# A change to a kernel

A Trainium2 kernel in raw Bass. Each change is traced through the code before it is run; then its result is given, and at the end why.

## The inputs

From the reference program:

~~~python
kernel_name = 'mk_decoder_postln_d1_seqx_r8_77d78c'
~~~

The reference program's inputs, by name, type and shape:

~~~text
x: float32 [64, 128, 128]
ctx_1024: float32 [64, 77, 128]
L0_attn_W_in: float32 [128, 512]
L0_attn_conv_w: float32 [256, 4]
L0_attn_conv_b: float32 [256]
L0_attn_W_x: float32 [256, 96]
L0_attn_W_dt: float32 [64, 256]
L0_attn_b_dt: float32 [256]
L0_attn_A_log: float32 [256, 16]
L0_attn_D: float32 [256]
L0_attn_W_out: float32 [256, 128]
L0_xattn_Wq: float32 [128, 128]
L0_xattn_Wk: float32 [128, 128]
L0_xattn_Wv: float32 [128, 128]
L0_xattn_gru_wih: float32 [384, 128]
L0_xattn_gru_whh: float32 [384, 128]
L0_xattn_gru_bih: float32 [384]
L0_xattn_gru_bhh: float32 [384]
L0_xattn_slot_norm_w: float32 [128]
L0_xattn_input_norm_w: float32 [128]
L0_ffn_Wr: float32 [128, 8]
L0_ffn_br: float32 [8]
L0_ffn_W1: float32 [8, 128, 512]
L0_ffn_W2: float32 [8, 512, 128]
~~~

## The kernel

This version passes the check below. Parts that the changes do not touch are left out, as marked.

~~~python
from contextlib import ExitStack
import concourse.bass as bass
from concourse import mybir
ALU = mybir.AluOpType
ACT = mybir.ActivationFunctionType
F32 = mybir.dt.float32
BF16 = mybir.dt.bfloat16
I32 = mybir.dt.int32
AX_X = mybir.AxisListType.X
P = 128
GB = 4
T = GB * P
# ... lines 13 to 21 left out
def need(eng, sem, value):
    if isinstance(value, int) and value <= 0:
        return
    eng.wait_ge(sem, value)
# ... lines 26 to 75 left out
def mamba_stage(nc, t, sb, psum, sem, x1T, ident, made, NG, NS, C, R):
# ... lines 77 to 81 left out
    RING = 4
# ... lines 83 to 148 left out
    z_full = sem("z_full")
# ... lines 150 to 337 left out
    def _(act):
# ... lines 339 to 376 left out
        def gates(g):
            act.preload_act_table_set("silu_and_others")
            need(act, yz_ready, g)
            for c in range(C):
                act.wait_ge(z_full, after(C, c, g))
# ... lines 382 to 525 left out
    def _(pe):
# ... lines 527 to 557 left out
        def fill_z(g, c, last):
# ... lines 559 to 564 left out
            pe.matmul(ps_misc[BANK[f"z{c}"]][:], w_in[:, (C + c) * P:(C + c + 1) * P], x_slot(g), start=True, stop=True).then_inc(z_full, 1)
# ... lines 566 to 658 left out
ITERS = 3
def slot_stage(nc, t, sb, psum, sem, x1T, ident, made, xs, pieces, base, base_start, e_index, NG):
# ... lines 661 to 663 left out
    RING = 8
# ... lines 665 to 673 left out
    units = [(q * FOUR + k, j) for q in range(NG // FOUR) for j in range(ITERS) for k in range(FOUR)]
    place_of = {unit: n for n, unit in enumerate(units)}
    N = len(units)
    ROUND = FOUR * ITERS
    ready = {}
    for g in range(NG):
        spread = 2 * (g % FOUR) if g < NG - FOUR else 0
        ready[place_of[g, ITERS - 1] + 3 + spread] = g
# ... lines 682 to 687 left out
    vw = sb("vw", [M, RING, GB, 3 * P])
# ... lines 689 to 729 left out
    which = [sb(f"which{k}", [P, GB]) for k in range(2)]
# ... lines 731 to 740 left out
    ps_z = psum("ps_z", [P, T])
    ps_hn = psum("ps_hn", [P, T])
    ps_xn = psum("ps_xn", [P, T])
# ... lines 744 to 764 left out
    z_full = sem("slot_z_full")
    xn_full = sem("xn_full")
# ... lines 767 to 773 left out
    z_read = sem("z_read")
# ... lines 775 to 781 left out
    weighed = sem("weighed")
    reset_done = sem("reset_done")
    pre_done = sem("pre_done")
# ... lines 785 to 794 left out
    labels_made = sem("labels_made")
    dest_cast = sem("dest_cast")
    padded = sem("padded")
    spare_padded = sem("spare_padded")
    ctx_loaded = [sem(f"ctx_loaded{k}") for k in range(2)]
    ctx_sumsq = [sem(f"ctx_sumsq{k}") for k in range(2)]
    ctx_root = [sem(f"ctx_root{k}") for k in range(2)]
    kq_loaded = [sem(f"kq_loaded{k}") for k in range(RING)]
    vw_loaded = [sem(f"vw_loaded{k}") for k in range(RING)]
    passed2 = [sem(f"passed2_{k}") for k in range(2)]
    def ev(names, name, n):
        return after(len(names), names.index(name), n)
    def live(n):
        return 0 <= n < N
    def post(n, late):
        return ready.get(n - late)
    def h_in(n):
        g, j = units[n]
        return x1T[:, g * T:(g + 1) * T] if j == 0 else h[g % RING][:]
    def wait_h(eng, n):
        g, j = units[n]
        if j > 0:
            eng.wait_ge(state_made, ev(STATE, "h", place_of[g, j - 1]))
    def columns(ap, b):
        return ap[:, b * P:(b + 1) * P]
    def root_at(g):
        return g - 1 if g < FOUR else (g // FOUR - 1) * ROUND + ITERS * (g % FOUR) + 1
    def ctx_parts(n):
        for g in range(2, NG):
            if n == max(0, root_at(g) - 2):
                yield g, range(0, 2)
            if n == max(0, root_at(g) - 1):
                yield g, range(2, GB)
    def ctx_roots(n):
        for g in range(2, NG):
            if n == root_at(g):
                yield g
    block = nc.Block()
    blk = block.__enter__()
    @blk.sync
    def _(sp):
        sp.wait_ge(kq_stored, 16 * NG)
        sp.wait_ge(vw_stored, 32 * NG)
        def load_ctx(g):
            need(sp, ctx_sumsq[g % 2], g // 2 * GB)
            sp.dma_start(ctx[:, g % 2], t["ctx_1024"][g * GB:(g + 1) * GB].rearrange("b m d -> m b d")).then_inc(ctx_loaded[g % 2], 16)
        def load_kq(g):
            sp.dma_start(kq[:, g % RING], kq_rows[g]).then_inc(kq_loaded[g % RING], 16)
        def load_vw(g):
            sp.dma_start(vw[:, g % RING], vw_rows[g].rearrange("(b m) f -> m b f", m=M)).then_inc(vw_loaded[g % RING], 16)
        load_kq(0)
        load_ctx(0)
        for dst, src in [
            (w_r[:], t["L0_ffn_Wr"]),
            (bih[:], t["L0_xattn_gru_bih"].rearrange("(j p) -> p j", p=P)),
            (bhh[:], t["L0_xattn_gru_bhh"].rearrange("(j p) -> p j", p=P)),
            (b_r[:], t["L0_ffn_br"].rearrange("(o e) -> o e", o=1).broadcast_to([P, NE])),
        ]:
            sp.dma_start(dst, src, allow_slow_non_contiguous=True).then_inc(w_in_place, 16)
        load_kq(1)
        load_ctx(1)
        load_vw(0)
        for g in range(2, FOUR):
            load_kq(g)
            load_vw(g - 1)
        load_ctx(2)
        load_ctx(3)
        load_vw(FOUR - 1)
        pad = pad_rows[:].rearrange("p r d -> p (r d)").rearrange("p (o x) -> p o x", o=1)
        def clear_page(q):
            sp.dma_start(xs_pages[bass.ds(q, 1)].rearrange("q p e x -> p (q e) x"), pad.broadcast_to([P, NE, PER * XROW])).then_inc(padded, 16)
        sp.wait_ge(const2, 18)
        sp.dma_start(xs_spare, pad.broadcast_to([P, 2, PER * XROW])).then_inc(spare_padded, 16)
        clear_page(0)
        for g in range(FOUR, RING):
            load_ctx(g)
            load_kq(g)
            load_vw(g)
        sp.wait_ge(spare_padded, 16)
        sp.wait_ge(padded, 16)
# ... lines 875 to 881 stand in the diff
                q = g // 2 - 2
                sp.wait_ge(padded, q * 16)
                clear_page(q)
        for q in range(NQ - 2, NQ):
            sp.wait_ge(padded, q * 16)
            clear_page(q)
    @blk.gpsimd
    def _(pool):
        pool.memset(ones[:], 1.0).then_inc(const2, 1)
        pool.memset(mean_one[:], 1.0 / P).then_inc(const2, 1)
        pool.memset(m_half[:], -0.5).then_inc(const2, 1)
        pool.memset(carry[:], 1.0).then_inc(const2, 1)
        pool.memset(pad_rows[:], 0.0).then_inc(const2, 1)
        pool.iota(e_index[:], pattern=[[1, NE]], base=0, channel_multiplier=0, allow_small_or_imprecise_dtypes=True).then_inc(const2, 1)
        pool.iota(base[:], pattern=[[CAP, NE]], base=0, channel_multiplier=0, allow_small_or_imprecise_dtypes=True).then_inc(const2, 1)
        pool.iota(base_start[:], pattern=[[CAP, NE]], base=0, channel_multiplier=0, allow_small_or_imprecise_dtypes=True).then_inc(const2, 1)
        for k in range(2):
            pool.iota(ids[:, k], pattern=[[P, GB]], base=k * T, channel_multiplier=1, allow_small_or_imprecise_dtypes=True).then_inc(const2, 1)
        pool.memset(not_after[:], 0.0).then_inc(const2, 1)
        for k in range(2):
            pool.memset(ex[k][:], 1.0).then_inc(const2, 1)
            pool.memset(rse[k][:], RMS_EPS).then_inc(const2, 1)
        pool.wait_ge(const2, 15)
        pool.memset(carry[:, :, 0:1], 0.0).then_inc(const2, 1)
        pool.memset(pad_rows[:, :, P + 1:P + 2], NOWHERE).then_inc(const2, 1)
        pool.affine_select(out=not_after[:], in_=not_after[:], compare_op=ALU.is_gt, fill=-1.0, base=0,
                           pattern=[[1, P]], channel_multiplier=-1).then_inc(const2, 1)
        pool.wait_ge(const2, 18)
        def root_ctx(g):
            k, turn = g % 2, g // 2
            hold(pool, ctx_sumsq[k], turn * GB + GB, passed2[1])
            if g >= RING:
                hold(pool, weighed, place_of[g - RING, ITERS - 1] + 1, passed2[1])
            pool.tensor_scalar_add(ctx_r[:, g % RING], ctx_ss[:, k], RMS_EPS).then_inc(ctx_root[k], 1)
            hold(pool, ctx_root[k], 2 * turn + 1, passed2[1])
            pool.tensor_tensor(ctx_r[:, g % RING], ctx_r[:, g % RING], m_half[0:M], ALU.pow).then_inc(ctx_root[k], 1)
        def root(n):
            pool.wait_ge(meaned, n + 1)
            pool.tensor_tensor(rs[n % 2][:], ms[n % 2][:], m_half[:], ALU.pow).then_inc(rooted, 1)
        def halve(n):
            wait_h(pool, n)
            need(pool, state_made, ev(STATE, "keep", n - 2))
            pool.tensor_scalar(half[n % 2][:], h_in(n), 0.5, None, ALU.mult).then_inc(halved, 1)
        def residual(g):
            hold(pool, state_made, ev(STATE, "h", place_of[g, ITERS - 1]), passed2[1])
            need(pool, u_full, 2 * (g - 2) + 2)
            pool.tensor_tensor(res2[g % 2][:], h[g % RING][:], x1T[:, g * T:(g + 1) * T], ALU.add).then_inc(summed, 1)
        def over_e(ap):
            return ap.rearrange("p (b o) -> p b o", o=1).broadcast_to([P, GB, NE])
        def logits(g):
            k = g % 2
            hold(pool, moments_made, ev(MOMENTS, "mv", g), passed2[1])
            pool.tensor_scalar_add(rstd2[k][:], mv2[k][:, :, 1], LN_EPS).then_inc(logits_made, 1)
            hold(pool, logits_made, ev(LOGITS, "veps", g), passed2[1])
            need(pool, routed, g - 1)
            pool.tensor_tensor(rstd2[k][:], rstd2[k][:], m_half[:], ALU.pow).then_inc(logits_made, 1)
            hold(pool, logits_made, ev(LOGITS, "rstd", g), passed2[1])
            pool.tensor_tensor(lg[k][:], tok[k][:, :, P:], over_e(rstd2[k][:]), ALU.mult).then_inc(logits_made, 1)
            hold(pool, logits_made, ev(LOGITS, "scaled", g), passed2[1])
            pool.tensor_tensor(lg[k][:], lg[k][:], b_r[:].rearrange("p (o e) -> p o e", o=1).broadcast_to([P, GB, NE]), ALU.add).then_inc(logits_made, 1)
        def normed(g):
            k = g % 2
            hold(pool, scattered[k], 16 * GB * (g // 2), passed2[1])
            for b in range(GB):
                ins = pool.tensor_scalar(row[k][:, b, 0:P], tok[k][:, b, 0:P], mv2[k][:, b, 0:1], rstd2[k][:, b:b + 1], ALU.subtract, ALU.mult)
            ins.then_inc(rows_done, 1)
        def labels(g):
            k = g % 2
            hold(pool, choice_made, ev(CHOICE, "top", g), passed2[1])
            pool.tensor_scalar(row[k][:, :, P], top[k][:], 0.5, 0.5, ALU.mult, ALU.add).then_inc(labels_made, 1)
            pool.tensor_copy(row[k][:, :, P + 1], ids[:, k]).then_inc(labels_made, 1)
            hold(pool, labels_made, ev(LABELS, "id", g), passed2[1])
            pool.tensor_scalar_add(ids[:, k], ids[:, k], float(2 * T)).then_inc(labels_made, 1)
        def last_labels(g):
            k = g % 2
            hold(pool, choice_made, ev(CHOICE, "top", g), passed2[1])
            hold(pool, scattered[k], 16 * GB * (NQ - 1), passed2[1])
            pool.tensor_scalar(row[k][:, :, P], top[k][:], 0.5, 0.5, ALU.mult, ALU.add).then_inc(last_rows[k], 1)
            pool.tensor_copy(row[k][:, :, P + 1], ids[:, k]).then_inc(last_rows[k], 1)
        def scatter(g):
            k = g % 2
            hold(pool, ranks_made, ev(RANKS, "dest_f", g), passed2[1])
            pool.tensor_copy(dest[k][:], dest_f[k][:]).then_inc(dest_cast, 1)
            hold(pool, padded, (g // 2) * 16 + 16, passed2[1])
            hold(pool, dest_cast, g + 1, passed2[1])
            for b in range(GB):
                pool.indirect_dma_start(xs, bass.IndirectOffsetOnAxis(ap=dest[k][:, b:b + 1], axis=0), row[k][:, b, :], None).then_inc(scattered[k], 16)
        for n in range(LAST):
            if live(n):
                root(n)
            if n == 0:
                root_ctx(0)
                root_ctx(1)
            if live(n - 2):
                halve(n - 2)
            g = post(n, 0)
            if g is not None and g < NG - 1:
                residual(g)
            g = post(n, 6)
            if g is not None and g < NG - 2:
                scatter(g)
            g = post(n, 4)
            if g is not None and g < NG - 2:
                normed(g)
            g = post(n, 2)
            if g is not None:
                logits(g)
            g = post(n, 5)
            if g is not None:
                labels(g) if g < NG - 2 else last_labels(g)
            for g in ctx_roots(n):
                root_ctx(g)
        pool.wait_ge(padded, NQ * 16)
    @blk.scalar
    def _(act):
        def sum_ctx(g, batches):
            k, turn = g % 2, g // 2
            act.wait_ge(ctx_loaded[k], 16 * turn + 16)
            need(act, ctx_root[k], 2 * turn)
            for b in batches:
                act.activation(ctx_sq[:, k, b], ctx[:, k, b], ACT.Square, scale=SCALE, accum_out=ctx_ss[:, k, b:b + 1]).then_inc(ctx_sumsq[k], 1)
        def square(n):
            wait_h(act, n)
            need(act, ssq_full, n - 1)
            act.activation(sq[n % 2][:], h_in(n), ACT.Square).then_inc(squared, 1)
        def copy_scores(n):
            act.wait_ge(scores_full, n + 1)
            act.copy(sc[n % 2][:], ps_s[0:M]).then_inc(scored, 1)
        def exps(n):
            g, j = units[n]
            p = n % 2
            act.wait_ge(maxima_made, ev(MAXIMA, "nmx", n))
            for b in range(GB):
                act.activation(ex[p][0:M, b * P:(b + 1) * P], sc[p][:, b * P:(b + 1) * P], ACT.Exp,
                               bias=nmx[p][:, b:b + 1], scale=ctx_r[:, g % RING, b:b + 1], accum_out=se[p][:, b:b + 1]).then_inc(exped, 1)
        def gate_hn(n):
            act.wait_ge(hn_full, n + 1)
            need(act, reset_done, n)
            act.activation(hnb[:], ps_hn[:], ACT.Identity, bias=bias[:, 2:3], scale=0.5).then_inc(hn_read, 1)
        def gate_r(n):
            act.wait_ge(r_full, n + 1)
            act.activation(tr[:], ps_r[:], ACT.Tanh, bias=bias[:, 0:1], scale=0.5).then_inc(r_read, 1)
        def gate_z(n):
            act.wait_ge(z_full, n + 1)
            need(act, state_made, ev(STATE, "mix", n - 1))
            act.activation(tz[:], ps_z[:], ACT.Tanh, bias=bias[:, 1:2], scale=0.5).then_inc(z_read, 1)
        def gate_new(n):
            act.wait_ge(pre_done, n + 1)
            act.activation(nn[:], pre[:], ACT.Tanh, bias=bih[:, 2:3]).then_inc(new_read, 1)
        def read_u(g, part):
            act.wait_ge(u_full, 2 * g + part + 1)
            need(act, rows_done, g - 1)
            act.copy(tok[g % 2][:, 2 * part:2 * part + 2].rearrange("p b d -> p (b d)"), ps_u[:, 0:2 * (P + NE)]).then_inc(u_read, 1)
        def route_tanh(g):
            act.wait_ge(logits_made, ev(LOGITS, "logits", g))
            need(act, choice_made, ev(CHOICE, "less", g - 2))
            act.activation(route[g % 2][:], lg[g % 2][:], ACT.Tanh, scale=0.5).then_inc(routed, 1)
        square(0)
        sum_ctx(0, range(GB))
        sum_ctx(1, range(GB))
# ... lines 1042 to 1049 stand in the diff
                gate_hn(n - 2)
                gate_r(n - 2)
            g = post(n, 1)
            if g is not None:
                read_u(g, 0)
            if live(n + 1):
                square(n + 1)
# ... lines 1057 to 1062 stand in the diff
            g = post(n, 3)
            if g is not None:
                route_tanh(g)
            for g, batches in ctx_parts(n):
                sum_ctx(g, batches)
    @blk.vector
    def _(dve):
        def mean_sq(n):
            dve.wait_ge(ssq_full, n + 1)
            dve.tensor_scalar_add(ms[n % 2][:], ps_d[:, 0:GB], RMS_EPS).then_inc(meaned, 1)
        def maxima(n):
            g, j = units[n]
            p = n % 2
            dve.wait_ge(scored, n + 1)
            dve.wait_ge(spread_full, n + 1)
            dve.tensor_tensor(sc[p][:], sc[p][:], ps_rs[0:M], ALU.mult).then_inc(maxima_made, 1)
            hold(dve, maxima_made, ev(MAXIMA, "s", n), passed2[0])
            dve.reduce_max(mx[p][:], sc[p][:].rearrange("m (b s) -> m b s", b=GB), AX_X).then_inc(maxima_made, 1)
            dve.wait_ge(maxima_made, ev(MAXIMA, "mx", n))
            if j == 0:
                hold(dve, ctx_root[g % 2], 2 * (g // 2) + 2, passed2[0])
            dve.scalar_tensor_tensor(nmx[p][:], mx[p][:], -1.0, ctx_r[:, g % RING], ALU.mult, ALU.mult).then_inc(maxima_made, 1)
        def normaliser(n):
            g, j = units[n]
            p = n % 2
            dve.wait_ge(exped, n * GB + GB)
            dve.reciprocal(rse[p][0:M], se[p][:]).then_inc(inverse_made, 1)
            dve.wait_ge(inverse_made, ev(INVERSE, "rse", n))
            dve.tensor_tensor(rser[p][:], rse[p][0:M], ctx_r[:, g % RING], ALU.mult).then_inc(inverse_made, 1)
        def denominators(n):
            dve.wait_ge(den_full, n + 1)
            dve.reciprocal(rdn[n % 2][:], ps_d[:, 0:GB]).then_inc(shared, 1)
        def weights(n):
            p = n % 2
            dve.wait_ge(share_full, n + 1)
            dve.wait_ge(inverse_made, ev(INVERSE, "rser", n))
            for b in range(GB):
                s = slice(b * P, (b + 1) * P)
                ins = dve.scalar_tensor_tensor(at[p][:, s], ex[p][0:M, s], rser[p][:, b:b + 1], ps_d[0:M, s], ALU.mult, ALU.mult)
            ins.then_inc(weighed, 1)
        def reset(n):
            dve.wait_ge(hn_read, n + 1)
            dve.wait_ge(r_read, n + 1)
            dve.scalar_tensor_tensor(rh[:], tr[:], 1.0, hnb[:], ALU.add, ALU.mult).then_inc(reset_done, 1)
        def new_in(n):
            dve.wait_ge(reset_done, n + 1)
            dve.wait_ge(xn_full, n + 1)
            dve.tensor_tensor(pre[:], rh[:], ps_xn[:], ALU.add).then_inc(pre_done, 1)
        def kept(n):
            dve.wait_ge(z_read, n + 1)
            dve.wait_ge(halved, n + 1)
            dve.scalar_tensor_tensor(keep[:], tz[:], 1.0, half[n % 2][:], ALU.add, ALU.mult).then_inc(state_made, 1)
        def mixed(n):
            dve.wait_ge(new_read, n + 1)
            dve.scalar_tensor_tensor(mix[:], tz[:], 1.0, nn[:], ALU.subtract, ALU.mult).then_inc(state_made, 1)
        def new_h(n):
            g, j = units[n]
            dve.wait_ge(state_made, ev(STATE, "mix", n))
            if j == 0:
                need(dve, summed, g - RING + 1)
            dve.scalar_tensor_tensor(h[g % RING][:], mix[:], -0.5, keep[:], ALU.mult, ALU.add).then_inc(state_made, 1)
        def last_residual(g):
            dve.wait_ge(u_full, 2 * (g - 2) + 2)
            dve.wait_ge(state_made, ev(STATE, "h", place_of[g, ITERS - 1]))
            dve.tensor_tensor(res2[g % 2][:], h[g % RING][:], x1T[:, g * T:(g + 1) * T], ALU.add).then_inc(last_summed, 1)
        def statistics(g):
            k = g % 2
            dve.wait_ge(u_read, 2 * g + 2)
            for b in range(GB):
                ins = dve.bn_stats(stats2[k][:, b], tok[k][:, b, 0:P])
            ins.then_inc(moments_made, 1)
            hold(dve, moments_made, ev(MOMENTS, "stats", g), passed2[0])
            for b in range(GB):
                ins = dve.bn_aggr(mv2[k][:, b], stats2[k][:, b])
            ins.then_inc(moments_made, 1)
        def over_e(ap):
            return ap.rearrange("p (b o) -> p b o", o=1).broadcast_to([P, GB, NE])
        def over_b(ap):
            return ap.rearrange("p (o e) -> p o e", o=1).broadcast_to([P, GB, NE])
        def last_norm(g):
            k = g % 2
            dve.wait_ge(logits_made, ev(LOGITS, "rstd", g))
            dve.wait_ge(scattered[k], 16 * GB * (NQ - 1))
            for b in range(GB):
                ins = dve.tensor_scalar(row[k][:, b, 0:P], tok[k][:, b, 0:P], mv2[k][:, b, 0:1], rstd2[k][:, b:b + 1], ALU.subtract, ALU.mult)
            ins.then_inc(last_rows[k], 1)
        def highest(g):
            k = g % 2
            dve.wait_ge(routed, g + 1)
            need(dve, labels_made, ev(LABELS, "gate", g - 2))
            dve.reduce_max(top[k][:], route[k][:], AX_X).then_inc(choice_made, 1)
            hold(dve, choice_made, ev(CHOICE, "top", g), passed2[0])
            dve.tensor_tensor(cand[k][:], route[k][:], over_e(top[k][:]), ALU.is_lt).then_inc(choice_made, 1)
            hold(dve, choice_made, ev(CHOICE, "less", g), passed2[0])
            dve.scalar_tensor_tensor(cand[k][:], cand[k][:], float(NE), over_b(e_index[:]), ALU.mult, ALU.add).then_inc(choice_made, 1)
            hold(dve, choice_made, ev(CHOICE, "cand", g), passed2[0])
            dve.tensor_reduce(which[k][:], cand[k][:], AX_X, ALU.min).then_inc(choice_made, 1)
        def chosen_expert(g):
            k = g % 2
            hold(dve, choice_made, ev(CHOICE, "which", g), passed2[0])
            dve.tensor_tensor(hot[k][:].rearrange("p e b -> p b e"), over_b(e_index[:]), over_e(which[k][:]), ALU.is_equal).then_inc(choice_made, 1)
            flat = "p e b -> p (e b)"
            hold(dve, choice_made, ev(CHOICE, "hot", g), passed2[0])
            dve.tensor_tensor_scan(upto[k][:].rearrange(flat), carry[:].rearrange(flat), hot[k][:].rearrange(flat), 0.0, ALU.mult, ALU.add).then_inc(choice_made, 1)
        def ranks(g):
            k, n = g % 2, NE * GB
            ranked = ps_u[:, COUNT_AT:COUNT_AT + n].rearrange("p (e b) -> p e b", b=GB)
            dve.wait_ge(counted, g + 1)
            need(dve, dest_cast, g - 1)
            dve.tensor_tensor(place[k][:], ranked, base[:].rearrange("p (e o) -> p e o", o=1).broadcast_to([P, NE, GB]), ALU.add).then_inc(ranks_made, 1)
            hold(dve, ranks_made, ev(RANKS, "based", g), passed2[0])
            dve.tensor_tensor(base[:], base[:], ps_u[:, COUNT_AT + n:COUNT_AT + n + NE], ALU.add).then_inc(ranks_made, 1)
        def destinations(g):
            k = g % 2
            hold(dve, ranks_made, ev(RANKS, "base", g), passed2[0])
            dve.tensor_tensor(place[k][:], place[k][:], hot[k][:], ALU.mult).then_inc(ranks_made, 1)
            hold(dve, ranks_made, ev(RANKS, "chosen", g), passed2[0])
            dve.tensor_reduce(dest_f[k][:], place[k][:].rearrange("p e b -> p b e"), AX_X, ALU.add).then_inc(ranks_made, 1)
            if g >= NG - 2:
                dve.wait_ge(ranks_made, ev(RANKS, "dest_f", g))
                dve.sem_inc(last_dest[k], 1)
        dve.wait_ge(w_in_place, 16 * 4)
        dve.tensor_tensor(bias[:, 0:2], bih[:, 0:2], bhh[:, 0:2], ALU.add).then_inc(prep_v, 1)
        dve.wait_ge(prep_v, 1)
        dve.tensor_scalar_mul(bias[:, 0:2], bias[:, 0:2], 0.5).then_inc(prep_v, 1)
        dve.tensor_scalar_mul(bias[:, 2:3], bhh[:, 2:3], 0.5).then_inc(prep_v, 1)
        dve.tensor_copy(w_rows[:, 0:P], ident[:]).then_inc(prep_v, 1)
        dve.wait_ge(prep_pe, 1)
        dve.scalar_tensor_tensor(w_rows[:, P:], ps_u[:, 0:NE], -1.0 / P, w_r[:], ALU.mult, ALU.add).then_inc(prep_v, 1)
        dve.wait_ge(const2, 18)
        for n in range(LAST):
            if live(n):
                mean_sq(n)
            g = post(n, 2)
            if g is not None:
                statistics(g)
            if live(n - 3):
                kept(n - 3)
                mixed(n - 3)
                new_h(n - 3)
                if units[n - 3] == (NG - 1, ITERS - 1):
                    last_residual(NG - 1)
            if live(n):
                maxima(n)
            if live(n - 1):
# ... lines 1208 to 1213 stand in the diff
            if g is not None:
                highest(g)
                chosen_expert(g)
                if g >= NG - 2:
                    last_norm(g)
            g = post(n, 5)
            if g is not None:
                ranks(g)
# ... lines 1222 to 1229 stand in the diff
        made_counts = [0]
        def make_u(g, part):
            k = g % 2
            need(pe, u_read, made_u[0])
            need(pe, ranks_made, ev(RANKS, "base", made_counts[0] - 1))
            if g < NG - 1:
                pe.wait_ge(summed, g + 1)
            else:
                pe.wait_ge(last_summed, 1)
            for b in range(2 * part, 2 * part + 2):
                at_col = (b % 2) * (P + NE)
                ins = pe.matmul(ps_u[:, at_col:at_col + P + NE], res2[k][:, b * P:(b + 1) * P], w_rows[:], start=True, stop=True)
            ins.then_inc(u_full, 1)
            made_u[0] += 1
        def count(g):
            k, n = g % 2, NE * GB
            need(pe, u_read, made_u[0])
            need(pe, ranks_made, ev(RANKS, "base", made_counts[0] - 1))
            pe.wait_ge(choice_made, ev(CHOICE, "upto", g))
            ranked = ps_u[:, COUNT_AT:COUNT_AT + n]
            pe.matmul(ranked, not_after[:], hot[k][:].rearrange("p e b -> p (e b)"), start=True, stop=False, skip_group_check=True)
            pe.matmul(ranked, ones[:], upto[k][:].rearrange("p e b -> p (e b)"), start=False, stop=True, skip_group_check=True)
            pe.matmul(ps_u[:, COUNT_AT + n:COUNT_AT + n + NE], ones[:], upto[k][:, :, GB - 1], start=True, stop=True).then_inc(counted, 1)
            made_counts[0] += 1
        def ssq(n):
            pe.wait_ge(squared, n + 1)
            need(pe, weighed, n - 1)
            for b in range(GB):
                ins = pe.matmul(ps_d[:, b:b + 1], columns(sq[n % 2], b), mean_one[:], start=True, stop=True)
            ins.then_inc(ssq_full, 1)
        def scores(n):
            g, j = units[n]
            need(pe, scored, n)
            if j == 0:
                pe.wait_ge(kq_loaded[g % RING], 16 * (g // RING) + 16)
            for b in range(GB):
                ins = pe.matmul(ps_s[0:M, b * P:(b + 1) * P], kq[:, g % RING, b * M:(b + 1) * M], columns(h_in(n), b), start=True, stop=True)
            ins.then_inc(scores_full, 1)
        def root_spread(n):
            pe.wait_ge(rooted, n + 1)
            need(pe, maxima_made, ev(MAXIMA, "s", n - 1))
            for b in range(GB):
                ins = pe.transpose(ps_rs[0:M, b * P:(b + 1) * P], rs[n % 2][:, b:b + 1].broadcast_to([P, M]), ident[:])
            ins.then_inc(spread_full, 1)
        def den(n):
            p = n % 2
            pe.wait_ge(inverse_made, ev(INVERSE, "rse", n))
            pe.wait_ge(meaned, min(n + 2, N))
            for b in range(GB):
                ins = pe.matmul(ps_d[:, b:b + 1], columns(ex[p], b), rse[p][:, b:b + 1], start=True, stop=True)
            ins.then_inc(den_full, 1)
        def den_spread(n):
            pe.wait_ge(shared, n + 1)
            for b in range(GB):
                ins = pe.transpose(ps_d[0:M, b * P:(b + 1) * P], rdn[n % 2][:, b:b + 1].broadcast_to([P, M]), ident[:])
            ins.then_inc(share_full, 1)
        def gate_hn(n):
            need(pe, hn_read, n)
            pe.matmul(ps_hn[:], whhT[:, 2 * P:], h_in(n), start=True, stop=True).then_inc(hn_full, 1)
        def gate_h(n, k, bank, read):
            need(pe, read, n)
            pe.matmul(bank[:], whhT[:, k * P:(k + 1) * P], h_in(n), start=True, stop=False, skip_group_check=True)
        def gate_x(n, k, bank, full, adds):
            g, j = units[n]
            if j == 0 and k == 0:
                pe.wait_ge(vw_loaded[g % RING], 16 * (g // RING) + 16)
            pe.wait_ge(weighed, n + 1)
            for b in range(GB):
                ins = pe.matmul(bank[:, b * P:(b + 1) * P], vw[:, g % RING, b, k * P:(k + 1) * P], at[n % 2][:, b * P:(b + 1) * P],
                                start=not adds, stop=not adds or b == GB - 1, skip_group_check=True)
            ins.then_inc(full, 1)
        pe.wait_ge(const2, 2)
        ssq(0)
        scores(0)
        pe.wait_ge(const2, 18)
        pe.wait_ge(w_in_place, 16 * 4)
        pe.matmul(ps_u[:, 0:NE], ones[:], w_r[:], start=True, stop=True).then_inc(prep_pe, 1)
        for n in range(LAST):
            if live(n - 2):
                gate_hn(n - 2)
                gate_h(n - 2, 0, ps_r, r_read)
                gate_x(n - 2, 0, ps_r, r_full, True)
            if live(n):
                root_spread(n)
# ... lines 1314 to 1320 stand in the diff
                    pe.wait_ge(prep_v, 5)
                make_u(g, 0)
# ... lines 1323 to 1331 stand in the diff
            if g is not None:
                count(g)
            if live(n + 1):
                ssq(n + 1)
                scores(n + 1)
    block.__exit__(None, None, None)
def expert_stage(nc, t, sb, psum, sem, ident, xs, pieces, base, base_start, e_index, out):
    NE = t["L0_ffn_Wr"].shape[1]
    FF = t["L0_ffn_W1"].shape[2]
    FC = FF // P
    B = out.shape[0]
    NQ = B // (2 * GB)
    NT = B * P
    NJ = (NT + NE * (ROWS - 1)) // ROWS
    HALVES = ROWS // P
    NBUF = 6
    PEEL = 9
    row, dest_f, dest, scattered, last_dest, last_rows = pieces
    assert NBUF % 2 == 0 and (NJ - PEEL) % NBUF == 0 and PEEL % 2 == 1 and PEEL >= NBUF and FC == 4
    w1 = sb("w1", [P, NBUF, FF])
    w2 = sb("w2", [P, NBUF, FC, P])
    xrow = sb("xrow", [P, NBUF, HALVES, XROW])
    xcol = sb("xcol", [P, 2, ROWS])
    act_h = sb("act_h", [P, 2, FC, ROWS])
    total = sb("total", [P, NBUF, HALVES, P])
    target = sb("target", [P, NBUF, HALVES], I32)
    orow = sb("orow", [P, NBUF, HALVES, P])
    stats3 = sb("stats3", [P, NBUF, HALVES, 6])
    mv3 = sb("mv3", [P, NBUF, HALVES, 2])
    veps3 = sb("veps3", [P, NBUF, HALVES])
    rstd3 = sb("rstd3", [P, NBUF, HALVES])
    shift3 = sb("shift3", [P, NBUF, HALVES])
    m_half3 = sb("m_half3", [P, 2, HALVES])
    all_ones = sb("all_ones", [P, NE])
    j_index = sb("j_index", [P, NJ])
    count_f = sb("count_f", [P, NE])
    count_i = sb("count_i", [P, NE], I32)
    tiles = sb("tiles", [P, NE])
    tiles_end = sb("tiles_end", [P, NE])
    offset = sb("offset", [P, NE])
    ended = sb("ended", [P, NJ, NE])
    tile_e = sb("tile_e", [P, NJ])
    owner = sb("owner", [P, NJ, NE])
    tile_row = sb("tile_row", [P, NJ])
    expert = sb("expert", [P, NJ], I32)
    first_row = sb("first_row", [P, NJ], I32)
    ps_t = [psum(f"ps_t{k}", [P, T]) for k in range(2)]
    ps_h = [[psum(f"ps_h{k}{m}", [P, T]) for m in range(2)] for k in range(2)]
    ps_yy = [psum(f"ps_yy{k}", [P, T]) for k in range(2)]
    const3 = sem("const3")
    step = sem("step")
    rows_in = [sem(f"rows_in{k}") for k in range(NBUF)]
    weights_in = [sem(f"weights_in{k}") for k in range(NBUF)]
    xcol_full = sem("xcol_full")
    xcol_read = sem("xcol_read")
    h_full = sem("h_full")
    h_act = sem("h_act")
    y_full = sem("y_full")
    summed = sem("summed")
    stats_done = sem("stats_done")
    aggr_done = sem("aggr_done")
    veps_done = sem("veps_done")
    rooted3 = sem("rooted3")
    shifted = sem("shifted")
    row_done = sem("row_done")
    out_stored = [sem(f"out_stored{k}") for k in range(NBUF)]
    passed3 = sem("passed3")
    N_STEPS = 15
    AHEAD = 3
    out_rows = out.rearrange("b l d -> (b l) d")
    block = nc.Block()
    blk = block.__enter__()
    def over_tiles(eng, tile, tail):
        for j in range(PEEL):
            tile(j, j % NBUF, j // NBUF, j // 2)
        with eng.Fori(0, (NJ - PEEL) // NBUF) as i:
            for k in range(NBUF):
                j = PEEL + k
                tile(i * NBUF + j, j % NBUF, i + j // NBUF, i * (NBUF // 2) + j // 2)
        for j in range(NJ, NJ + tail):
# ... lines 1412 to 1615 left out
~~~

## The check

Each version is built for the chip and then run in the instruction-level simulator with its race detector on. The run must end, and the outputs must be finite and agree with the reference within bounds. A version can fail by a data race, a semaphore race, a deadlock, NaN or inf, wrong values, a read of memory that it has not written, or a refusal by the build. The simulator fills memory that was never written with NaN and refuses most reads of bytes that still belong to an earlier tile.

## Change 1, to the kernel above

~~~diff
--- before.py
+++ after.py
@@ -875,7 +875,7 @@
         clear_page(1)
         for g in range(RING, NG):
             load_ctx(g)
-            sp.wait_ge(xn_full, place_of[g - RING, ITERS - 1] + 1)
+            sp.wait_ge(z_full, place_of[g - RING, ITERS - 1] + 1)
             load_kq(g)
             load_vw(g)
             if g % 2:
@@ -1042,8 +1042,6 @@
         act.wait_ge(prep_v, 5)
         act.wait_ge(const2, 18)
         for n in range(LAST):
-            if live(n - 3):
-                gate_new(n - 3)
             if live(n):
                 copy_scores(n)
             if live(n - 2):
@@ -1057,6 +1055,7 @@
             if live(n):
                 exps(n)
             if live(n - 2):
+                gate_new(n - 2)
                 gate_z(n - 2)
             if g is not None:
                 read_u(g, 1)
@@ -1208,6 +1207,7 @@
                 denominators(n - 1)
             if live(n - 2):
                 reset(n - 2)
+                new_in(n - 2)
             if live(n - 1):
                 weights(n - 1)
             g = post(n, 4)
@@ -1222,8 +1222,6 @@
                 destinations(g)
             if live(n):
                 normaliser(n)
-            if live(n - 2):
-                new_in(n - 2)
     @blk.tensor
     def _(pe):
         made_u = [0]
@@ -1314,7 +1312,8 @@
             if live(n - 1):
                 den(n - 1)
             if live(n - 2):
-                gate_h(n - 2, 1, ps_z, z_read)
+                need(pe, pre_done, n - 2)
+                gate_x(n - 2, 2, ps_xn, xn_full, False)
             g = post(n, 1)
             if g is not None:
                 if g == 0:
@@ -1323,9 +1322,8 @@
             if live(n - 1):
                 den_spread(n - 1)
             if live(n - 2):
+                gate_h(n - 2, 1, ps_z, z_read)
                 gate_x(n - 2, 1, ps_z, z_full, True)
-                need(pe, pre_done, n - 2)
-                gate_x(n - 2, 2, ps_xn, xn_full, False)
             if g is not None:
                 make_u(g, 1)
             g = post(n, 4)
~~~

### Trace

1. The hunks in order.
 - SP: the reload of `kq`/`vw` slot `g % RING` waits on `z_full` instead of `xn_full`, same value.
 - ACT: `gate_new(n - 3)` leaves the loop head. `gate_new(n - 2)` is placed after `exps(n)`, before `gate_z(n - 2)`; it touches `pre`, `nn`, `pre_done`, `new_read`.
 - DVE: `new_in(n - 2)` moves from the loop tail to just after `reset(n - 2)`; it touches `rh`, `ps_xn`, `pre`.
 - PE: the `pre_done` wait and `gate_x(.., 2, ps_xn, ..)` move up to follow `den`. `gate_h(.., 1, ps_z, ..)` moves down, after `den_spread` and next to `gate_x(.., 1, ps_z, ..)`.

2. SP reload. For g=8 the value is place_of[0,2]+1 = 9. `z_full` is the local `sem("slot_z_full")`, one increment per unit, from the last `gate_x`. Could `vw` still be read for k=2? In the new PE order k=0, k=2 and k=1 are issued, and z is last. The Trainium skill (TensorE) states that matmuls start and complete in program order, so `z_full` ≥ 9 covers xn, and also the earlier `scores(8)` reads of `kq`. With the old semaphore z would have escaped; the swap matches the reorder.

3. One middle trip, n=5, m=3. PE: hn(3), r(3), root_spread(5), den(4), wait `pre_done` ≥ 3, xn(3), den_spread(4), h_z(3), x_z(3). DVE: kept/mixed/new_h(2), maxima(5), denominators(4), reset(3), new_in(3), weights(4), normaliser(5). ACT: copy_scores(5), gate_hn/r(3), square(6), exps(5), gate_new(3), gate_z(3).

4. Does this trip cycle? xn(3) needs `weighed` ≥ 4, from weights(3) on trip 4, and `pre_done` ≥ 3, from new_in(2) on trip 4. new_in(3) needs `xn_full` ≥ 4, which PE reaches after den(4); den needs `meaned` ≥ 6 from mean_sq(5), at the DVE trip's head. reset(3) needs ACT's gate_hn/r(3), before exps. weights(4) needs den_spread(4), which needs `shared` from denominators(4), already ahead. gate_z(3) needs mix(2), at DVE's head. mixed(2) needs gate_new(2), now on ACT trip 4. No cycle.

5. `pre`: could new_in(3) overwrite it while gate_new(2) reads? mixed(2) earlier in the DVE trip waits `new_read` ≥ 3. Closed. `rh`: reset(3) also follows that wait, and gate_new(2) itself waited for `pre_done` ≥ 3. The new read of `rh` straight behind reset has `dve.wait_ge(reset_done, n + 1)`.

6. `nn`: could the earlier gate_new(3) overwrite it under mixed(2)? gate_new(3) waits `pre_done` ≥ 4; new_in(3) is behind new_h(2), whose `wait_ge(state_made, ev(STATE, "mix", n))` means mix(2) finished. Closed.

7. `at[p]`: weights(4) writes at[0], read by gate_x(2, ·). The last reader is now z(2). kept(2), ahead of weights(4), waits `z_read` ≥ 3, hence `z_full` ≥ 3, hence all three gate_x(2) groups. Closed.

8. `h` is updated in place. The late `gate_h(n, 1)` reads `h_in(n)`; new_h(n) follows kept(n), which waits `z_read`, behind that same z group. Closed.

9. PSUM. `ps_xn` is rewritten only after `pre_done` ≥ m, so its VectorE read is over. `ps_z` opens with start=True after `z_read` ≥ m, then `gate_x` adds with start=False; only ps_z's own matmuls enter that tensor between. The xn group uses start=True per 128 disjoint columns with nothing to accumulate, so clearing the bits loses nothing.

10. First trips: for m=0 `need(pe, pre_done, 0)` returns; vw_loaded is waited for by k=0, still first. `const2` and bias waits precede the loop.

11. Last quad, with offsets from its first unit: do `make_u` waits collide with new_in? Ready trips are 11, 12, 13, 14, and the previous quad's last count is on PE trip 12, its ranks on DVE trip 13. PE trip 13 make_u(·,0) waits for those ranks; DVE now puts new_in(11) before ranks. new_in(11) needs xn(11), which PE issues before make_u. ACT's gate_hn/r(11) precede its read_u wait. Ranks then runs, make_u proceeds, z(11) and gate_z(11) follow. Had xn stayed after make_u this would cycle; it does not. Trip 14 runs kept/mixed(11), and gate_new(11) was on trip 13. Earlier quads have make_u on trips 0, 3, 6, 9 mod 12 and ranks on 1, 4, 7, 10: no clash.

12. Weighing: no fault is found. The riskiest points are the slot reload, closed by in-order matmul completion with z last, and the trip-13 chain, closed by xn standing ahead of `make_u(g, 0)`. `hold` and `LAST` are unseen; no changed unit runs later than before. The forecast is a pass.

Verdict before the run: it passes the check (chance of passing: 93 in 100).

### Result

The version passed the check. It also gave the right result on a Trainium2 chip.

## Why change 1 passed

A near version failed with a data race:

~~~text
RaceCondition: Single-core race (core 0)
WRITE(vw) without proper synchronization with prior op READ(vw) which is PE instruction #1377, but this WRITE is only synchronized with PE instructions through #1371. The current op is SDMA packets on HWDGE queue of SP (qSPDynamicHW) engines 0,1,2,3,4,5,6,7,8,9,10 (#401 on engine 0).
Prior Instruction I-14142 :  PE Matmult wait:S[weighed]>=9 out=[dt.float32@ps_z_set:[[512, 128], [1, 128]]] in=[dt.float32@at0_set:[[512, 77], [1, 128]], dt.float32@vw_set+128:[[12288, 77], [1, 128]]] start_tensor_calc=False stop_tensor_calc=False tile_size=(128, 128) tile_position=(0, 0) 
[cut]
~~~

From that version to this one:

~~~diff
--- before.py
+++ after.py
@@ -876,5 +876,5 @@
         for g in range(RING, NG):
             load_ctx(g)
-            sp.wait_ge(xn_full, place_of[g - RING, ITERS - 1] + 1)
+            sp.wait_ge(z_full, place_of[g - RING, ITERS - 1] + 1)
             load_kq(g)
             load_vw(g)
~~~

The riskiest point is the reload of `vw` slot `g % RING`. PE now issues `gate_x(n - 2, 2, ps_xn, xn_full, False)` before `den_spread`, and `gate_x(n - 2, 1, ps_z, z_full, True)` after it, so the z group reads the slot last. `sp.wait_ge(z_full, place_of[g - RING, ITERS - 1] + 1)` is 9 for g = 8. It covers the xn reads too, since the Trainium skill's TensorE page has matmuls completing in program order.

The near version waited on `xn_full`. Its message names a `vw` write unsynchronised with a PE read that waits `S[weighed]>=9`, goes to `ps_z`, reads `vw_set+128` and has start false. That is unit 8, k = 1, b = 0.

The ids fit. If #1371 is the last xn matmul of unit 8, four transposes of `den_spread(9)` and one `gate_h` follow, which makes the first z matmul #1377. The rule, from code and message, is that a slot's reload must wait for the last read in the new issue order. In the kernel before the change xn followed z, so `xn_full` was enough there.

Moving xn ahead of `make_u(g, 0)` also keeps the earlier `new_in`, now before `ranks`, from closing a cycle in the last quad (that cycle not run).

The trace in hindsight. The forecast was right. Step 2 decided it: it found z last in the new order and said that "With the old semaphore z would have escaped", which the near version's race confirms. Step 11's counts hold: ready trips 11 to 14, the previous quad's last count on trip 12 and its ranks on trip 13. The result settles for this run the doubts left by the unseen `LAST` and `hold` named in step 12; the chip's right result is given separately. The cycle that step 11 predicts for xn left after `make_u` is derived from the code and was not run.

To carry over. When matmul groups that read a reloaded slot are reordered, find which group is now issued last and check that the DMA's wait covers that group's reads, as a wait on that group's semaphore or on a later matmul's does. Also check that a consumer moved ahead of another wait's producer has its own producer moved ahead of that wait.
